# A change to a kernel

A Trainium2 kernel in raw Bass. Each change is traced through the code before it is run; then its result is given, and at the end why.

## The inputs

From the reference program:

~~~python
kernel_name = 'mk_gnn_preln_d1_gnn_r8_8262ed'
_drawn_inputs = setup_inputs
def setup_inputs(seed: int=0):
    np.random.seed(seed)
    _w = jnp.asarray
    def _rec_inputs():
        import jax
        import jax.numpy as jnp
        _gk = jax.random.key(seed)
        x = -0.0002117 + 1 * jax.random.normal(jax.random.fold_in(_gk, 1), (6250, 512), jnp.float32)
        src = jax.random.randint(jax.random.fold_in(_gk, 2), (100000,), 0, 6250, jnp.int32)
        dst = jax.random.randint(jax.random.fold_in(_gk, 3), (100000,), 0, 6250, jnp.int32)
        _o = jnp.argsort(dst, stable=True)
        src = src[_o]
        dst = dst[_o]
        return (x, src, dst)
    x, src, dst = _rec_inputs()
    def _L0_gnn_setup():
        import jax, jax.numpy as jnp
        import numpy as np
        N = 6250
        E = 20000
        D = 512
        H = 512
        NEG_SLOPE = 0.01
        def _cheb_norm(src, dst, n):
            deg = jax.ops.segment_sum(jnp.ones((src.shape[0],), jnp.float32), src, num_segments=n)
            dinv = jnp.where(deg > 0, jax.lax.rsqrt(jnp.maximum(deg, 1.0)), 0.0)
            return -dinv[src] * dinv[dst]
        def _cheb_conv(x, src, dst, norm, W0, W1, b):
            def prop(h):
                return jax.ops.segment_sum(h[src] * norm[:, None], dst, num_segments=x.shape[0])
            out = x @ W0
            tx1 = prop(x)
            out = out + tx1 @ W1
            return out + b
        def _layer_norm(x, gamma, beta, eps=1e-05):
            mu = jnp.mean(x, axis=-1, keepdims=True)
            var = jnp.mean(jnp.square(x - mu), axis=-1, keepdims=True)
            return (x - mu) * jax.lax.rsqrt(var + eps) * gamma + beta
        key = jax.random.key(seed)
        ks = jax.random.split(key, 8)
        s_in = 1.0 / np.sqrt(D)
        s_h = 1.0 / np.sqrt(H)
        x = jax.random.normal(ks[0], (N, D), jnp.float32)
        edge_index = jax.random.randint(ks[1], (2, E), 0, N, dtype=jnp.int64)
        return {'x': x, 'W1_0': jax.random.normal(ks[2], (D, H), jnp.float32) * s_in, 'W1_1': jax.random.normal(ks[3], (D, H), jnp.float32) * s_in, 'b1': jnp.zeros((H,), jnp.float32), 'gamma': jnp.ones((H,), jnp.float32), 'beta': jnp.zeros((H,), jnp.float32), 'W2_0': jax.random.normal(ks[4], (H, H), jnp.float32) * s_h, 'W2_1': jax.random.normal(ks[5], (H, H), jnp.float32) * s_h, 'b2': jnp.zeros((H,), jnp.float32), 'edge_index': edge_index}
    _L0_gnn_all = _L0_gnn_setup()
    _L0_gnn_in = {k: v for k, v in _L0_gnn_all.items() if k in ('W1_0', 'W1_1', 'b1', 'gamma', 'beta', 'W2_0', 'W2_1', 'b2')}
    del _L0_gnn_all
    return {'x': x, 'src': src, 'dst': dst, 'L0_gnn_W1_0': _L0_gnn_in['W1_0'], 'L0_gnn_W1_1': _L0_gnn_in['W1_1'], 'L0_gnn_b1': _L0_gnn_in['b1'], 'L0_gnn_gamma': _L0_gnn_in['gamma'], 'L0_gnn_beta': _L0_gnn_in['beta'], 'L0_gnn_W2_0': _L0_gnn_in['W2_0'], 'L0_gnn_W2_1': _L0_gnn_in['W2_1'], 'L0_gnn_b2': _L0_gnn_in['b2']}
def setup_inputs(seed=0):
    import zlib
    import numpy as np
    out = dict(_drawn_inputs(seed))
    spreads = {'L0_gnn_b1': (0.0, 0.1),
     'L0_gnn_gamma': (1.0, 0.2),
     'L0_gnn_beta': (0.0, 0.1),
     'L0_gnn_b2': (0.0, 0.1)}
    factors = {}
    for name, (base, spread) in spreads.items():
        noise = np.random.default_rng([zlib.crc32(name.encode()), seed]).standard_normal(out[name].shape)
        drawn = base * np.exp(spread * noise) if base else spread * noise
        out[name] = jnp.asarray(drawn.astype(out[name].dtype))
    for name, factor in factors.items():
        out[name] = (out[name] * factor).astype(out[name].dtype)
    return out
~~~

## The kernel

This version passes the check below. Parts that the changes do not touch are left out, as marked.

~~~python
from contextlib import ExitStack
import concourse.bass as bass
from concourse import mybir
F32 = mybir.dt.float32
F32R = mybir.dt.float32r
I32 = mybir.dt.int32
U32 = mybir.dt.uint32
BF16 = mybir.dt.bfloat16
ALU = mybir.AluOpType
ACT = mybir.ActivationFunctionType
AX_X = mybir.AxisListType.X
P = 128
# ... lines 13 to 15 left out
    def __init__(self, sem, base=0):
        self.sem, self.base, self.n = sem, base, 0
    def add(self, instruction):
        instruction.then_inc(self.sem, 1)
        self.n += 1
    def settle(self, engine):
        engine.wait_ge(self.sem, self.base + self.n)
def gnn_kernel(nc, x, src, dst, W10, W11, b1, gamma, beta, W20, W21, b2, out):
    N, D = x.shape
    E = src.shape[0]
    KC = D // P
    TR = 125
    NT = N // TR
    TA = 112
# ... lines 30 to 42 stand in the diff
    GROUP = SHORT + 3 * SLOTS
    S = -(-E // P)
    REST = E - (S - 1) * P
    FB = S // P
    NC = 53
    K = NC - 1
    BASE_MAX = N - P
    NEAR = N - 2 * P
    STATIC = 120
    Q = 32
    STRIPS = ((0, 5), (3, 10), (7, 14), (10, SLOTS))
    BOUNDS = ((3, False, 1), (5, True, 1), (7, False, 2), (10, True, 2), (10, False, 3), (14, True, 3))
    ROUNDS = 7
    LAST_STRIPS = ((0, 5), (1, 9), (5, 13), (9, SLOTS))
# ... lines 57 to 60 left out
    TILE_SHIFT = 22
    TILE_MUL = -(-2**TILE_SHIFT // NT)
    assert NT * TR == N and EP * EC == E and HC * HT == EC and HC % 2 == 0 and HT % 2 == 1
    assert NC % 4 == 1 and S == NC // 4 * GROUP + SLOTS and 0 < REST < P
    assert STATIC * (NC - 1) >= BASE_MAX
    for node in range(N):
        exact = node * TILE_MUL
        for near in (exact * (1 - 2.0**-23), exact * (1 + 2.0**-23)):
            assert int(near) >> TILE_SHIFT == node // NT and near < 2**31
    table = [nc.dram_tensor(f"table{n}", [N, w], F32, kind="Internal").ap() for n, w in enumerate((RW, D))]
    node_scales = nc.dram_tensor("node_scales", [N, NSC], F32, kind="Internal").ap()
    ctx = ExitStack()
    with ctx:
        def sb(name, shape, dt=F32):
            return ctx.enter_context(nc.sbuf_tensor(name, shape, dt))
        def sem(name):
            return ctx.enter_context(nc.semaphore(name))
# ... lines 78 to 80 left out
        node_rows = arena[0:TR, 0:NT * RW].rearrange("p (t n) -> p t n", n=RW)
        nodes = node_rows[:, :, 0:D]
        def room(first, count):
            return arena[:, at_rooms + first * D:at_rooms + (first + count) * D].rearrange("p (c n) -> p c n", n=D)
        rows = [arena[:, u * SLOTS * RW:(u + 1) * SLOTS * RW].rearrange("p (c n) -> p c n", n=RW) for u in range(SETS)]
        weights_2 = [room(k * KC, KC) for k in range(2)]
        bias1, bias2, gam, bet = [room(2 * KC + n, 1)[:, 0, :] for n in range(4)]
        at_own = 2 * KC + 4
# ... lines 89 to 91 left out
        gen_rows = arena[0:EP, at_rooms + ROOMS * D:]
        assert at_own + 7 == ROOMS and at_rooms + ROOMS * D + RW >= NT * RW
        hots = sb("hots", [P, 2 * SLOTS * P])
        hots_next = sb("hots_next", [P, 2 * Q])
        w_all = sb("w_all", [P, 2 * KC * D])
        weights_1 = [w_all[:, k * KC * D:(k + 1) * KC * D].rearrange("p (k n) -> p k n", n=D) for k in range(2)]
        weights = [weights_1, weights_2]
        ident = sb("ident", [P, P])
        iota_f = sb("iota_f", [P, P])
        iota_i = sb("iota_i", [P, P], I32)
        part_i = sb("part_i", [P, 1], I32)
        part_f = sb("part_f", [P, 1])
# ... lines 104 to 109 left out
        src_i = sb("src_i", [EP, EC], I32)
        dst_f = sb("dst_f", [EP, EC])
        work = sb("work", [P, 5, D])
        node_vec = sb("node_vec", [TR, 11, NT])
        scal_all = sb("scal_all", [TR, NT, NSC])
# ... lines 115 to 120 stand in the diff
        mv = sb("mv", [P, 2])
        veps = sb("veps", [P, 2])
        std = sb("std", [P, 1])
        nxt_i = sb("nxt_i", [EP, 1], I32)
        viol = sb("viol", [EP, 2])
# ... lines 126 to 128 left out
        last_edge = sb("last_edge", [1, SLOTS], I32)
        slot_edge = sb("slot_edge", [1, K // 4, GROUP], I32)
# ... lines 131 to 134 left out
        gen_idx = sb("gen_idx", [EP, 1], I32)
        gen_loc = sb("gen_loc", [EP, 1])
        counts1 = sb("counts1", [P, P])
        gen_hot = counts1[0:EP, :]
        near_f, near_m, loc_near = [sb(f"near{n}", [P, SHORT])[:, :] for n in range(3)]
        idx_near = sb("idx_near", [P, SHORT], I32)
        ids_near = sb("ids_near", [P, 3, SHORT], BF16)
        ownT, sloped, carry = [work[:, 0, :], work[:, 1, :]], work[:, 2, :], work[:, 3, :]
# ... lines 143 to 152 stand in the diff
        iota_n = sel[0:EP, 0:TR].bitcast(BF16).rearrange("p (n c) -> p n c", c=2)
# ... lines 154 to 160 stand in the diff
        hi_i, lo_f = idx_near[:, :], loc_near
        lo_hots = work[:, :, :].rearrange("p a b -> p (a b)")[:, 0:SHORT * NT].rearrange("p (c n) -> p c n", n=NT)
        first_factors = loc_all[:, S:S + SHORT]
        assert SHORT * P <= KC * D and S + SHORT <= (FB + 1) * P
        counts = [iota_i[:, :].bitcast(F32), counts1[:, :]]
        near_rows = [w_all[:, k * D:(k + 1) * D] for k in range(2)]
        iota_pairs = counts1[:, :].bitcast(BF16).rearrange("p (n c) -> p n c", c=2)
        def pair_hots(array):
            return array.bitcast(BF16)[:, 0:SHORT * P].rearrange("p (g n c) -> p g n c", n=P, c=2)
        near_dst = pair_hots(dst_rows[:, :])
        near_src = pair_hots(work[:, 3:5, :].rearrange("p a b -> p (a b)"))
        assert SHORT % 2 == 0 and SHORT * P <= 2 * (FB + 1) * P and SHORT * P <= 4 * D and NEAR == BASE_MAX - P
# ... lines 173 to 178 stand in the diff
        s_dhalf = sem("half_products_done")
        s_nstep, s_nidx, s_nhot = sem("near_steps"), sem("near_indices_ready"), sem("near_hots_ready")
        s_nsum, s_ncount, s_nrows = sem("near_counts_summed"), sem("near_counts_ready"), sem("near_rows_in")
        s_w = [sem(f"w{L}_in") for L in range(2)]
        s_vec = sem("bias_gamma_beta_in")
        s_iota = sem("iota_done")
        s_const = sem("constants_done")
        s_setup = sem("setup_steps")
        s_x = [sem(f"x_in{g}") for g in range(NG)]
# ... lines 188 to 194 stand in the diff
        s_factor, s_factor_out = sem("row_factors_ready"), sem("row_factors_out")
        s_scales, s_scal_out = sem("node_scales_ready"), sem("node_scales_out")
        s_ha, s_hd = sem("scalar_h_ready"), sem("vector_h_ready")
        s_viol, s_violsum = sem("viol_ready"), sem("viol_in_psum")
        s_base, s_basesum, s_flag = sem("base_ready"), sem("base_in_psum"), sem("flag_ready")
# ... lines 200 to 204 left out
        s_first, s_spread, s_hihot = sem("first_factor_steps"), sem("sources_spread"), sem("source_hots_ready")
        s_group, s_fac = sem("factor_groups_in_psum"), sem("first_factors_ready")
        s_tab = sem("table0_out")
        s_gath = [[sem(f"slot_rows_in{u}_{c}") for c in range(SLOTS)] for u in range(SETS)]
# ... lines 209 to 238 left out
        def first_slot(i):
            return i // 4 * GROUP + (SHORT + (i % 4 - 1) * SLOTS if i % 4 else 0)
# ... lines 241 to 247 left out
        def strips_of(i, c):
            return [t for t, (c0, c1) in enumerate(LAST_STRIPS if i == NC - 1 else STRIPS) if c0 <= c < c1]
# ... lines 250 to 253 left out
        def hot_of(n, c):
            at = (n % 2 * SLOTS + c) * P
            return hots[:, at:at + P]
        def hot_next_of(n):
            return hots_next[:, n % 2 * Q:(n % 2 + 1) * Q]
# ... lines 259 to 266 left out
        def _(sp):
            x_rows = x.rearrange("(p t) n -> p t n", t=NT)
            table_rows = table[0].rearrange("(p t) n -> p t n", t=NT)
            parts = ((0, TA), (TA, TR))
            src_rows = src.rearrange("(p c) -> p c", p=EP)
            for n0, n1 in parts:
                sp.dma_start(src_i[n0:n1, :], src_rows[n0:n1, :]).then_inc(s_src, 16)
# ... lines 274 to 283 stand in the diff
                sp.dma_start(target[0:S - 1 - FB * P, FB * P:(FB + 1) * P],
                             array[FB * P * P:(S - 1) * P].rearrange("(p c) -> p c", c=P)).then_inc(s, 16)
                sp.dma_start(target[S - 1 - FB * P:S - FB * P, FB * P:FB * P + REST],
                             array[(S - 1) * P:E].rearrange("(p c) -> p c", c=REST)).then_inc(s, 16)
            sp.wait_ge(s_setup, 3)
            for g in range(1, NG):
# ... lines 290 to 293 left out
                t0, t1 = XG[g] if g > 1 else 0, XG[g + 1]
                sp.wait_ge(s_ha, sum(t not in DVE_TILES for t in range(t1)))
                if any(t in DVE_TILES for t in range(t1)):
                    sp.wait_ge(s_hd, sum(t in DVE_TILES for t in range(t1)))
                for n0, n1 in parts:
                    sp.dma_start(table_rows[n0:n1, t0:t1, :], node_rows[n0:n1, t0:t1, :]).then_inc(s_tab, 16)
            sp.wait_ge(s_tab, 2 * 16 * (NG - 1))
            sp.wait_ge(s_factor, 1)
# ... lines 302 to 316 stand in the diff
            def load_own(L, i, scales=True):
                u = (L * NC + i) % 2
                first = first_node(i)
                sp.dma_start(own[u], table[L][bass.ds(first, P), 0:D]).then_inc(s_own[u], 16)
# ... lines 321 to 325 left out
            def store_chunk(array, i, s):
                if i == NC - 1:
                    sp.dma_start(array[BASE_MAX:N, :], stage).then_inc(s, 16)
                else:
                    sp.dma_start(array[bass.ds(first_node(i), P), :], stage).then_inc(s, 16)
            sp.wait_ge(s_base, 1)
            sp.wait_ge(s_tab, 2 * 16 * (NG - 1))
            def general(L):
                if L == 0:
                    load_weights()
                    for target, array in ((bias1, b1), (gam, gamma), (bet, beta), (bias2, b2)):
                        sp.dma_start(target, array.partition_broadcast(P)).then_inc(s_vec, 16)
                    for k, w in enumerate((W20, W21)):
                        sp.dma_start(weights[1][k], w.rearrange("(k p) n -> p k n", p=P)).then_inc(s_w[1], 16)
# ... lines 340 to 352 left out
            def layer(L):
                if L == 0:
# ... lines 355 to 359 left out
                    for target, array in ((bias1, b1), (gam, gamma), (bet, beta), (bias2, b2)):
                        sp.dma_start(target, array.partition_broadcast(P)).then_inc(s_vec, 16)
# ... lines 362 to 371 left out
                if L == 0:
                    for k, w in enumerate((W20, W21)):
                        sp.dma_start(weights[1][k], w.rearrange("(k p) n -> p k n", p=P)).then_inc(s_w[1], 16)
                array, s, s_ready = (out, s_out, s_fin) if L else (table[1], s_tab1, s_hs1)
                for i in range(NC):
# ... lines 377 to 384 left out
                    store_chunk(array, i, s)
# ... lines 386 to 394 left out
                layer(1)
                sp.wait_ge(s_out, 16 * (NC + 1))
        @block.gpsimd
# ... lines 398 to 407 stand in the diff
            pool.wait_ge(s_idx, 48)
            nc.gpsimd.tensor_copy(loc_all[:, 0:FB * P], idx_all[:, 0:FB * P]).then_inc(s_rows, 1)
            nc.gpsimd.tensor_copy(loc_all[0:S - FB * P, FB * P:], idx_all[0:S - FB * P, FB * P:]).then_inc(s_rows, 1)
            pool.wait_ge(s_tab, 2 * 16 * (NG - 1))
            pool.wait_ge(s_idxr, 2)
            for c in range(SHORT):
# ... lines 414 to 417 left out
            def general(L):
                if L == 1:
                    pool.wait_ge(s_gout, 16 * (NC + 1))
                else:
                    pool.wait_ge(s_tab, 2 * 16 * (NG - 1))
                    pool.wait_ge(s_factor_out, 48)
                with pool.Fori(0, NC) as i:
                    n = L * NC + i
                    with pool.Fori(0, EC) as e:
                        m = n * EC + e
                        pool.wait_ge(s_gmm, m + 1)
                        nc.gpsimd.tensor_copy(gen_idx[:, :], src_i[:, bass.ds(e, 1)]).then_inc(s_gidx, 1)
# ... lines 430 to 435 left out
                    pool.wait_ge(s_gmm, (n + 1) * EC + 1)
                    pool.sem_inc(s_pass, 1)
                    nc.gpsimd.inc_swdge_sem([s_ggath], [16 * EC], mode="sub")
                    pool.sem_inc(s_greset, 1)
            def layer(L):
# ... lines 441 to 445 left out
                for i in range(1 - L, NC):
# ... lines 447 to 452 left out
                    for c in range(slots_of(i)):
                        at = first_slot(i) + c
# ... lines 455 to 470 left out
        def _(act):
            with nc.allow_non_contiguous_dma(reason="single edges of the edge list"):
# ... lines 473 to 478 left out
                act.dma_start(last_edge[:, :],
                              bass.AP(dst.tensor, (S - SLOTS) * P, [[E, 1], [P, SLOTS]])).then_inc(s_bounds, 16)
                act.wait_ge(s_setup, 1)
                act.dma_start(nxt_i[0:EP - 1, :],
                              dst[EC:E].rearrange("(p c) -> p c", c=EC)[:, 0:1]).then_inc(s_nxt, 16)
            dst_lists = dst.rearrange("(p c) -> p c", p=EP)
            for n0, n1 in ((0, TA), (TA, EP)):
                act.dma_start(dst_i[n0:n1, :], dst_lists[n0:n1, :]).then_inc(s_dst, 16)
            act.wait_ge(s_const, 1)
            nc.scalar.activation(veps[:, 1:2], ones[:, :], ACT.Sqrt)
            def act_tiles(g):
                return [t for t in range(XG[g], XG[g + 1]) if t not in DVE_TILES]
            def row_sums(g):
                act.wait_ge(s_x[g], 32)
                for t in act_tiles(g):
                    last = nc.scalar.activation(nodes[:, t, :], nodes[:, t, :], ACT.Copy, accum_out=col(row_sum, t))
                last.then_inc(s_sums, 1)
# ... lines 496 to 499 left out
            def row_squares(g):
# ... lines 501 to 503 left out
                for j, t in enumerate(act_tiles(g)):
                    last = nc.scalar.activation(junk[:, j, :], nodes[:, t, :], ACT.Square, bias=col(nmean, t),
                                                accum_out=col(row_ssq, t))
                last.then_inc(s_ssq, 1)
            def row_relus(g):
                for t in act_tiles(g):
                    nc.scalar.activation(nodes[:, t, :], nodes[:, t, :], ACT.Relu, bias=col(nmean, t)).then_inc(s_ha, 1)
            row_sums(0)
            row_means(0)
            for g in range(NG):
                if g + 1 < NG:
                    row_sums(g + 1)
                row_squares(g)
                if g + 1 < NG:
                    row_means(g + 1)
                row_relus(g)
# ... lines 520 to 526 stand in the diff
            act.wait_ge(s_vdeg, 1)
            nc.scalar.activation(sqrt_veps_deg, veps_deg, ACT.Sqrt).then_inc(s_sqvdeg, 1)
            act.wait_ge(s_deg1, 1)
            nc.scalar.activation(sqdeg, deg1, ACT.Sqrt).then_inc(s_sqdeg, 1)
            nc.scalar.activation(row_std, row_veps, ACT.Sqrt).then_inc(s_sqdeg, 1)
            act.wait_ge(s_tab, 2 * 16 * (NG - 1))
            act.wait_ge(s_factor, 1)
            with nc.allow_non_contiguous_dma(reason="the factor in each row of the table"):
                act.dma_start(table[0].rearrange("(p t) n -> p t n", t=NT)[0:ACT_ROWS, :, D:RW],
# ... lines 536 to 609 left out
        def _(dve):
# ... lines 611 to 620 left out
            setup.add(nc.vector.memset(nxt_i[:, :], N))
            setup.add(nc.vector.memset(idx_all[0:S - FB * P, FB * P:], 0))
            setup.add(nc.vector.memset(dst_rows[0:S - FB * P, FB * P:], N))
            setup.add(nc.vector.memset(ones[:, :], 1.0))
            setup.add(nc.vector.memset(ones_row[:, :], 1.0))
            setup.add(nc.vector.memset(zeros_b[:, :], 0.0))
# ... lines 627 to 646 stand in the diff
            def order():
                dve.wait_ge(s_dst, 32)
                setup.add(nc.vector.tensor_copy(dst_f[:, :], dst_i))
                dve.wait_ge(s_nxt, 16)
                setup.add(nc.vector.tensor_copy(viol[:, 1:2], nxt_i[:, :]))
                setup.settle(dve)
                setup.add(nc.vector.tensor_tensor(sortcmp[:, 0:EC - 1], dst_f[:, 0:EC - 1], dst_f[:, 1:EC],
                                                  ALU.is_gt))
                setup.add(nc.vector.tensor_tensor(sortcmp[:, EC - 1:EC], dst_f[:, EC - 1:EC], viol[:, 1:2],
                                                  ALU.is_gt))
                setup.settle(dve)
                nc.vector.reduce_max(viol[:, 0:1], sortcmp, AX_X).then_inc(s_viol, 1)
            def bases():
# ... lines 660 to 669 left out
                setup.add(nc.vector.tensor_tensor(flags[:, K:2 * K - 1], end[:, 0:K - 1], after[:, 0:K - 1], ALU.is_gt))
                setup.add(nc.vector.tensor_scalar(flags[:, 2 * K - 1:3 * K - 1], begin[:, 0:K], float(BASE_MAX), None,
                                                  ALU.is_gt))
                setup.add(nc.vector.tensor_scalar(flags[:, 3 * K - 1:3 * K], begin[:, K:NC], float(BASE_MAX), None,
                                                  ALU.is_le))
                setup.add(nc.vector.tensor_scalar_min(clipped[:, 0:K], begin[:, 0:K], float(BASE_MAX)))
                setup.add(nc.vector.memset(clipped[:, K:NC], float(BASE_MAX)))
                setup.add(nc.vector.tensor_scalar(fixed, iota_f[0:1, 0:NC], float(STATIC), float(BASE_MAX), ALU.mult,
                                                  ALU.min))
                setup.settle(dve)
                setup.add(nc.vector.tensor_scalar(flags[:, 0:K], width, float(P), None, ALU.is_gt))
                dve.wait_ge(s_bounds, 32)
# ... lines 682 to 695 stand in the diff
                                                      float(BASE_MAX + strip * Q), None,
                                                      ALU.is_lt if after_it else ALU.is_ge))
                dve.wait_ge(s_violsum, 1)
                setup.add(nc.vector.tensor_copy(flags[:, 3 * K:3 * K + 1], misc_ps[0:1, 128:129]))
# ... lines 700 to 703 left out
                setup.add(nc.vector.tensor_scalar(flag_f[:, 1:2], flag_f[:, 0:1], 0.0, None, ALU.is_gt))
                setup.settle(dve)
                nc.vector.tensor_copy(flag_i[:, :], flag_f[:, 1:2]).then_inc(s_flag, 1)
                setup.add(nc.vector.scalar_tensor_tensor(out=begin, in0=fixed, scalar=flag_f[:, 1:2], in1=clipped,
                                                         op0=ALU.mult, op1=ALU.add))
                setup.settle(dve)
                nc.vector.tensor_copy(base_i[:, :], begin).then_inc(s_base, 1)
            def hist_hots(t, to, n, ids):
# ... lines 712 to 718 stand in the diff
            def tile_stats(t):
                dve.wait_ge(s_x[max(g for g in range(NG) if XG[g] <= t)], 32)
                norm.add(nc.vector.bn_stats(stats[0:TR, 0, :], nodes[:, t, :]))
            def tile_mean(t):
                norm.settle(dve)
                dve.sem_inc(s_dpass, 1)
                norm.add(nc.vector.bn_aggr(mv[0:TR, :], stats[0:TR, 0, :]))
            def tile_relu(t):
                norm.settle(dve)
                nc.vector.tensor_scalar(nodes[:, t, :], nodes[:, t, :], mv[0:TR, 0:1], 0.0, ALU.subtract,
                                        ALU.max).then_inc(s_hd, 1)
                norm.add(nc.vector.tensor_scalar(col(row_ssq, t), mv[0:TR, 1:2], float(D), None, ALU.mult))
            first = Count(s_first)
            edge_ids()
            for t in range(HT):
# ... lines 734 to 743 stand in the diff
                    dve.wait_ge(s_rows, 1)
                    first.add(nc.vector.tensor_scalar(hi_rows_i, loc_all[0:SHORT, 0:P], float(TILE_MUL), None, ALU.mult))
                    first.settle(dve)
                    first.add(nc.vector.tensor_single_scalar(hi_rows_i, hi_rows_i, TILE_SHIFT, ALU.logical_shift_right))
                    first.settle(dve)
                    first.add(nc.vector.tensor_copy(hi_rows, hi_rows_i))
            def source_hots(n):
                c0, c1 = 4 * n, min(4 * n + 4, SHORT)
                dve.wait_ge(s_spread, n + 1)
                nc.vector.tensor_scalar(hi_hots[:, c0 * P:c1 * P], spread_ps[n % 2][0:TR, 0:(c1 - c0) * P],
                                        part_f[0:TR, 0:1], None, ALU.is_equal).then_inc(s_hihot, 1)
            def second_halves():
                dve.wait_ge(s_idxr, 2)
                first.add(nc.vector.tensor_scalar(hi_i, idx_all[:, 0:SHORT], float(TILE_MUL), None, ALU.mult))
                first.settle(dve)
                first.add(nc.vector.tensor_single_scalar(hi_i, hi_i, TILE_SHIFT, ALU.logical_shift_right))
                first.settle(dve)
                first.add(nc.vector.scalar_tensor_tensor(out=lo_f, in0=hi_i, scalar=-float(NT), in1=idx_all[:, 0:SHORT],
                                                         op0=ALU.mult, op1=ALU.add))
                first.settle(dve)
                first.add(nc.vector.tensor_tensor(lo_hots, iota_f[:, 0:NT].unsqueeze(1).to_broadcast([P, SHORT, NT]),
                                                  lo_f.unsqueeze(2).to_broadcast([P, SHORT, NT]), ALU.is_equal))
            def take_factors():
                dve.wait_ge(s_group, 1)
                first.settle(dve)
                for bank, (c0, c1) in enumerate(((0, 10), (10, SHORT))):
                    first.add(nc.vector.tensor_tensor(
                        lo_hots[:, c0:c1, :], lo_hots[:, c0:c1, :],
                        spread_ps[bank][:, 0:(c1 - c0) * NT].rearrange("p (c n) -> p c n", n=NT), ALU.mult))
                first.settle(dve)
                nc.vector.reduce_sum(first_factors, lo_hots, AX_X).then_inc(s_fac, 1)
            post = Count(s_post)
            norm.settle(dve)
            dve.wait_ge(s_ssq, NG)
# ... lines 778 to 786 stand in the diff
            source_hots(1)
            order()
            source_hots(2)
# ... lines 790 to 796 stand in the diff
            post.add(nc.vector.tensor_copy(scal_all[:, :, 5], sqdeg))
            post.settle(dve)
            post.add(nc.vector.scalar_tensor_tensor(out=neg_dinv, in0=dinv, scalar=-1.0, in1=hasdeg, op0=ALU.mult,
                                                    op1=ALU.mult))
            post.add(nc.vector.tensor_scalar(scal_all[:, :, 3], dinv, SLOPE, None, ALU.mult))
            post.settle(dve)
            post.add(nc.vector.tensor_tensor(scal_all[:, :, 0], neg_dinv, row_std, ALU.mult))
            post.add(nc.vector.tensor_tensor(scal_all[:, :, 4], neg_dinv, dinv, ALU.mult))
            post.settle(dve)
# ... lines 806 to 809 left out
            post.add(nc.vector.tensor_copy(base_f[:, :], misc_ps[:, 192:192 + NC]))
            post.settle(dve)
            groups = loc_all[:, SHORT:SHORT + K // 4 * GROUP].rearrange("p (g s) -> p g s", s=GROUP)
            longs = groups[:, :, 0:3 * SLOTS].rearrange("p g (j c) -> p g j c", c=SLOTS)
            group_bases = base_f[:, 1:NC].rearrange("p (g j) -> p g j", j=4)
            for j in range(4):
                post.add(nc.vector.tensor_tensor(
                    loc_next[:, :].rearrange("p (g j) -> p g j", j=4)[:, :, j], groups[:, :, j * SLOTS],
                    base_f[:, 0:K].rearrange("p (g j) -> p g j", j=4)[:, :, j], ALU.subtract))
            post.add(nc.vector.tensor_scalar(loc_sel[:, :], part_f[:, :], base_f[:, NC - 2:NC - 1], float(BASE_MAX),
                                             ALU.add, ALU.subtract))
            post.settle(dve)
            post.add(nc.vector.tensor_tensor(longs, longs, group_bases[:, :, 0:3].unsqueeze(3).to_broadcast(
                [P, K // 4, 3, SLOTS]), ALU.subtract))
            post.add(nc.vector.tensor_tensor(groups[:, :, 3 * SLOTS:], groups[:, :, 3 * SLOTS:],
                                             group_bases[:, :, 3:4].to_broadcast([P, K // 4, SHORT]), ALU.subtract))
            post.add(nc.vector.tensor_scalar(sel[:, :], iota_f[:, :], loc_sel[:, 0:1], None, ALU.is_equal))
            post.settle(dve)
            nc.vector.tensor_scalar(loc_all[:, S - 1:S], loc_all[:, S - 1:S], float(BASE_MAX),
# ... lines 829 to 833 left out
            def hots_near(to, k):
                nc.vector.tensor_tensor(
                    to, iota_pairs.unsqueeze(1).to_broadcast([P, SHORT // 2, P, 2]),
                    ids_near[:, k, :].rearrange("p (g c) -> p g c", c=2).unsqueeze(2).to_broadcast(
                        [P, SHORT // 2, P, 2]), ALU.is_equal).then_inc(s_nhot, 1)
            def count_first():
# ... lines 840 to 846 left out
                nc.vector.scalar_tensor_tensor(out=idx_near[:, :], in0=near_f, scalar=float(NEAR), in1=near_f,
                                               op0=ALU.is_lt, op1=ALU.mult).then_inc(s_nidx, 1)
# ... lines 849 to 882 left out
            def general(L):
                with dve.Fori(0, NC) as i:
# ... lines 885 to 887 left out
                    with dve.Fori(0, EC) as e:
                        m = n * EC + e
                        dve.wait_ge(s_gmm, m + 1)
                        nc.vector.tensor_tensor(gen_loc[:, :], dst_f[:, bass.ds(e, 1)],
                                                base_f[0:EP, bass.ds(i, 1)], ALU.subtract).then_inc(s_gloc, 1)
                        dve.wait_ge(s_gloc, m + 1)
                        if L == 0:
                            dve.wait_ge(s_ggath, 16 * (e + 1))
                            nc.vector.tensor_scalar(gen_hot, iota_f[0:EP, :], gen_loc[:, 0:1],
                                                    gen_rows[:, D:D + 1], ALU.is_equal, ALU.mult).then_inc(s_ghot, 1)
                        else:
                            nc.vector.tensor_scalar(gen_hot, iota_f[0:EP, :], gen_loc[:, 0:1], None,
                                                    ALU.is_equal).then_inc(s_ghot, 1)
# ... lines 901 to 906 left out
                    if L == 0:
# ... lines 908 to 927 left out
                        nc.vector.scalar_tensor_tensor(out=stage, in0=mm, scalar=scale(i, 2), in1=sloped,
                                                       op0=ALU.mult, op1=ALU.max).then_inc(s_gfin, 1)
# ... lines 930 to 934 left out
            def conv_stats(i, u):
# ... lines 936 to 938 left out
                parts = products(i, u)
# ... lines 940 to 965 left out
            def finish1(i, u):
                for n, (mm, cols) in enumerate(products(i, u)):
# ... lines 968 to 971 left out
                    last = nc.vector.scalar_tensor_tensor(out=stage[:, cols], in0=mm, scalar=scale(i, 2),
                                                          in1=sloped[:, cols], op0=ALU.mult, op1=ALU.max)
                last.then_inc(s_hs1, 1)
            def finish2(i):
# ... lines 976 to 979 left out
                nc.vector.scalar_tensor_tensor(out=mm_ps[u][:, :], in0=mm_ps[u][:, :], scalar=scale(i, 5),
                                               in1=xin[u], op0=ALU.mult, op1=ALU.add).then_inc(s_res, 1)
# ... lines 982 to 990 left out
            def finish_last(i):
                u = (NC + i) % 2
                parts = products(i, u)
# ... lines 994 to 996 left out
                for n, (mm, cols) in enumerate(parts):
# ... lines 998 to 1001 left out
                    last = nc.vector.scalar_tensor_tensor(out=stage[:, cols], in0=mm, scalar=scale(i, 5),
                                                          in1=xin[u][:, cols], op0=ALU.mult, op1=ALU.add)
                last.then_inc(s_fin, 1)
# ... lines 1005 to 1049 left out
        def _(pe):
            def transposes(to, source):
                for k in range(KC):
                    last = nc.tensor.transpose(to[:, k * P:(k + 1) * P], source[:, k * P:(k + 1) * P], ident[:, :])
                return last
            def dense(to, source, w, start, stop):
                return dense_cols(to[:, :], bass.ds(0, D), source, w, start, stop)
            def dense_cols(to, cols, source, w, start, stop):
                for k in range(KC):
                    last = nc.tensor.matmul(to, source[:, k * P:(k + 1) * P], w[:, k, cols],
                                            start=start and k == 0, stop=stop and k == KC - 1)
                return last
            def turn(to, source):
                for b in range(FB + 1):
                    n = min(P, S - b * P)
                    last = nc.tensor.transpose(to[b // 4][:, b % 4 * P:b % 4 * P + n], source[0:n, b * P:(b + 1) * P],
                                               ident[0:n, 0:n])
                return last
# ... lines 1068 to 1078 stand in the diff
            pe.wait_ge(s_rows, 2)
            turn(src_ps, loc_all).then_inc(s_idxps, 1)
            with pe.Fori(TURN_AT // 2, HT // 2) as k:
# ... lines 1082 to 1089 stand in the diff
                for c in range(4 * n, min(4 * n + 4, SHORT)):
                    last = nc.tensor.matmul(spread_ps[n % 2][0:TR, c % 4 * P:(c % 4 + 1) * P],
                                            ident[0:SHORT, c:c + 1].to_broadcast([SHORT, TR]), hi_rows,
                                            start=True, stop=True)
                last.then_inc(s_spread, 1)
            pe.wait_ge(s_first, 3)
# ... lines 1096 to 1098 left out
            nc.tensor.matmul(misc_ps[0:1, 128:129], viol[:, 0:1], ones[0:EP, 0:1], start=True,
# ... lines 1100 to 1105 left out
            for c in range(SHORT):
                bank, at = divmod(c, 10)
                last = nc.tensor.matmul(spread_ps[bank][:, at * NT:(at + 1) * NT], hi_hots[:, c * P:(c + 1) * P],
                                        factors[:, :, 0], start=True, stop=True)
            last.then_inc(s_group, 1)
            pe.wait_ge(s_base, 1)
            nc.tensor.matmul(misc_ps[:, 192:192 + NC], ones_row[:, :], chunk_f[:, 0, :], start=True,
# ... lines 1113 to 1115 left out
            zero_row = zeros_b[:, 0:1].to_broadcast([P, D])
            def general(L):
                pe.wait_ge(s_w[L], 32)
                with pe.Fori(0, NC) as i:
# ... lines 1120 to 1122 left out
                    nc.tensor.matmul(tx_ps[0][:, :], zeros_b[:, :], zero_row, start=True, stop=False)
# ... lines 1124 to 1129 left out
                    nc.tensor.matmul(tx_ps[0][:, :], zeros_b[:, :], zero_row, start=False, stop=True).then_inc(s_gtx, 1)
# ... lines 1131 to 1137 left out
                    dense(mm_ps[0], txT, weights[L][1], False, True).then_inc(s_gd, 1)
            def count_near(k):
                pe.wait_ge(s_nhot, 2 + k)
                for c in range(SHORT):
                    last = nc.tensor.matmul(count_ps[:, k * P:(k + 1) * P], near_src[:, c // 2, :, c % 2],
                                            near_dst[:, c // 2, :, c % 2], start=c == 0, stop=c == SHORT - 1)
                last.then_inc(s_nsum, 1)
# ... lines 1145 to 1159 left out
            def strip_sum(L, i, t, c, start, stop):
                n = L * NC + i
                strip = slice(t * Q, (t + 1) * Q)
                return nc.tensor.matmul(tx_ps[n % 2][strip, :], hot_of(n, c)[:, strip], rows_of(n, c)[:, 0:D],
                                        start=start, stop=stop)
            def sums_last(L):
# ... lines 1166 to 1170 left out
                for c in range(SLOTS):
                    slot_ready(L, i, c)
                    for t in strips_of(i, c):
                        last = strip_sum(L, i, t, c, False, c == LAST_STRIPS[t][1] - 1)
                last.then_inc(s_tx, 1)
# ... lines 1176 to 1185 left out
            def dense_own(L, i):
# ... lines 1187 to 1192 left out
                for mm, cols in products(i, n % 2):
                    last = dense_cols(mm, cols, ownT[n % 2], weights[L][0], True, False)
                last.then_inc(s_do, 1)
            def sums(L, i):
# ... lines 1197 to 1200 left out
                for r in range(ROUNDS):
# ... lines 1202 to 1205 left out
                    for t in range(4):
# ... lines 1207 to 1209 left out
                        if c0 <= c < c1:
# ... lines 1211 to 1213 left out
                            last = strip_sum(L, i, t, c, c == c0, c == c1 - 1 and not (t == 3 and follows))
                if follows:
# ... lines 1216 to 1218 left out
                    last = nc.tensor.matmul(tx_ps[n % 2][P - Q:P, :], hot_next_of(n), rows_of(n + 1, 0)[:, 0:D],
                                            start=False, stop=True)
                last.then_inc(s_tx, 1)
            def dense_tx(L, i):
                n = L * NC + i
                pe.wait_ge(s_txT, n + 1)
                parts = products(i, n % 2)
                for k, (mm, cols) in enumerate(parts):
                    last = dense_cols(mm, cols, txT, weights[L][1], False, True)
                    last.then_inc(s_d1 if k == len(parts) - 1 else s_dhalf, 1)
            def layer(L):
# ... lines 1230 to 1234 left out
                pe.wait_ge(s_w[L], 32)
# ... lines 1236 to 1276 left out
~~~

## The check

Each version is built for the chip and then run in the instruction-level simulator with its race detector on. The run must end, and the outputs must be finite and agree with the reference within bounds. A version can fail by a data race, a semaphore race, a deadlock, NaN or inf, wrong values, a read of memory that it has not written, or a refusal by the build. The simulator fills memory that was never written with NaN and refuses most reads of bytes that still belong to an earlier tile.

## Change 1, to the kernel above

~~~diff
--- before.py
+++ after.py
@@ -30,13 +30,14 @@
     ACT_ROWS = 48
     XG = (0, 2) + tuple(range(5, NT, 5)) + (NT - 2, NT)
     NG = len(XG) - 1
-    DVE_TILES = (4, 9, 14, 18, 19, 23, 24, 28, 29, 33, 34, 39, 43, 44, 49)
-    DVE_AT = (1, 2, 4, 5, 6, 7, 8, 9, 10, 11, 12, 13, 14, 15, 16)
+    DVE_TILES = (4, 9, 14, 19, 24, 28, 29, 34, 39, 43, 44, 49)
+    DVE_AT = (2, 4, 6, 8, 10, 12, 13, 15, 17, 18, 19, 20)
     TURN_AT = 18
     RW = D + 2
     EP = 125
     EC = E // EP
     HC = 32
+    HR, HQ = 64, 2 * NT
     HT = EC // HC
     SLOTS = 15
     SHORT = SLOTS - 1
@@ -115,6 +116,9 @@
         factors = sb("factors", [TR, NT, RW - D])
         scal = sb("scal", [P, NC * NSC])
         ones = sb("ones", [P, 1])
+        hist_sb = sb("hist_sb", [HR, HQ])
+        halves = sb("halves", [HR, TR + 1])
+        part_half = sb("part_half", [HR, 1])
         ones_row = sb("ones_row", [1, P])
         zeros_b = sb("zeros_b", [P, P], BF16)
         stats = sb("stats", [P, 2, 6])
@@ -143,10 +147,12 @@
         (row_sum, nmean, row_ssq, row_veps, deg1, veps_deg, sqrt_veps_deg, row_std, sqdeg, hasdeg, neg_dinv) = [
             node_vec[:, n, :] for n in range(11)]
         dinv, rstd = scal_all[:, :, 2], scal_all[:, :, 1]
-        rhot = w_all[0:EP, 0:P * HC].bitcast(BF16).rearrange("p (u g n c) -> p u g n c", u=2, n=P, c=2)
+        rhot = [w_all[0:EP, u * HR * HC // 2:(u + 1) * HR * HC // 2].bitcast(BF16).rearrange(
+            "p (g n c) -> p g n c", n=HR, c=2) for u in range(2)]
         work_e = work[0:EP, :, :].rearrange("p a b -> p (a b)")
-        at_ids = NT * HC
-        qhot = work_e[:, 0:at_ids].bitcast(BF16).rearrange("p (u g n c) -> p u g n c", u=2, n=NT, c=2)
+        at_ids = HQ * HC // 2
+        qhot = [array.bitcast(BF16).rearrange("p (g n c) -> p g n c", n=HQ, c=2)
+                for array in (w_all[0:EP, KC * D:KC * D + at_ids], work_e[:, 0:at_ids])]
         r_b = work_e[:, at_ids:at_ids + EC // 2].bitcast(BF16)
         q_b = work_e[:, at_ids + EC // 2:at_ids + EC].bitcast(BF16)
         junk = hots[0:TR, :].bitcast(BF16)[:, 0:5 * D].rearrange("p (j n) -> p j n", n=D)
@@ -154,7 +160,8 @@
         scratch = work_e[:, 0:EC]
         tmp1 = scratch.bitcast(I32)
         sortcmp = scratch
-        assert 2 * P * HC // 2 <= 2 * KC * D and at_ids + EC <= 5 * D and 5 * D // 2 <= 2 * SLOTS * P
+        assert HR * HC <= KC * D and at_ids <= KC * D and at_ids + EC <= 5 * D and 5 * D // 2 <= 2 * SLOTS * P
+        assert (HR - 1) * HQ >= N > (HR - 2) * HQ and TR <= 2 * HR
         dst_i = dst_f[:, :].bitcast(I32)
         hi_rows_i, hi_rows = iota_i[0:SHORT, :], counts1[0:SHORT, :]
         hi_hots = w_all[0:TR, KC * D:KC * D + SHORT * P]
@@ -173,6 +180,7 @@
         ps = [ctx.enter_context(nc.psum_tensor(f"ps{n}", [P, 512], F32)) for n in range(8)]
         tx_ps, tr_ps, mm_ps, own_ps, half_ps = [ps[0], ps[1]], ps[2], [ps[3], ps[4]], ps[5], ps[6]
         hist_ps, misc_ps, count_ps = ps[5], ps[6], ps[7]
+        deg_ps = misc_ps[0:TR, 0:NT]
         src_ps, dst_ps, spread_ps = (ps[0], ps[1]), (ps[3], ps[4]), (ps[2], ps[7])
         s_src, s_dst, s_nxt, s_edges = sem("src_in"), sem("dst_in"), sem("nxt_in"), sem("chunk_edges_in")
         s_bounds = sem("slot_edges_in")
@@ -188,7 +196,7 @@
         s_sums, s_mean, s_ssq = sem("row_sums_ready"), sem("mean_ready"), sem("row_squares_ready")
         s_ln = sem("vector_norm_steps")
         s_hhot, s_hist = sem("hist_hots_ready"), sem("hist_hots_used")
-        s_histend = sem("hist_ready")
+        s_histend, s_histcopy, s_deg = sem("hist_ready"), sem("hist_copied"), sem("degrees_in_psum")
         s_post = sem("post_steps")
         s_vdeg, s_sqvdeg = sem("veps_deg_ready"), sem("sqrt_veps_deg_ready")
         s_deg1, s_sqdeg = sem("deg_ready"), sem("sqrt_deg_ready")
@@ -274,10 +282,6 @@
             for n0, n1 in parts:
                 sp.dma_start(nodes[n0:n1, XG[0]:XG[1], :], x_rows[n0:n1, XG[0]:XG[1], :],
                              max_dma_last_dim=4 * D).then_inc(s_x[0], 16)
-            for g in range(1, NG, 2):
-                for n0, n1 in parts:
-                    sp.dma_start(nodes[n0:n1, XG[g]:XG[g + 1], :], x_rows[n0:n1, XG[g]:XG[g + 1], :],
-                                 max_dma_last_dim=4 * D).then_inc(s_x[g], 16)
             def slot_rows(array, target, s):
                 sp.dma_start(target[:, 0:FB * P].rearrange("p (b c) -> p b c", c=P),
                              array[0:FB * P * P].rearrange("(b p c) -> p b c", p=P, c=P)).then_inc(s, 16)
@@ -302,15 +306,16 @@
             with nc.allow_non_contiguous_dma(reason="the factor in each row of the table"):
                 for n0, n1 in ((ACT_ROWS, TA), (TA, TR)):
                     sp.dma_start(table_rows[n0:n1, :, D:RW], factors[n0:n1, :, :]).then_inc(s_factor_out, 16)
-            sp.dma_start(weights[0][0], W10.rearrange("(k p) n -> p k n", p=P)).then_inc(s_w[0], 16)
             sp.wait_ge(s_scales, 1)
             sp.dma_start(node_scales.rearrange("(p t) c -> p (t c)", t=NT),
                          scal_all[:, :, :].rearrange("p t c -> p (t c)")).then_inc(s_scal_out, 16)
             def first_node(i):
                 return sp.value_load(base_i[0:1, bass.ds(i, 1)], min_val=0, max_val=BASE_MAX)
             def load_weights():
-                sp.wait_ge(s_group, 1)
-                sp.dma_start(weights[0][1], W11.rearrange("(k p) n -> p k n", p=P)).then_inc(s_w[0], 16)
+                for k, w in enumerate((W10, W11)):
+                    if k:
+                        sp.wait_ge(s_group, 1)
+                    sp.dma_start(weights[0][k], w.rearrange("(k p) n -> p k n", p=P)).then_inc(s_w[0], 16)
                 sp.wait_ge(s_scal_out, 16)
             def load_scales(u, i, first):
                 sp.dma_start(scal[:, bass.ds(i * NSC, NSC)], node_scales[bass.ds(first, P), :]).then_inc(s_own[u], 16)
@@ -398,10 +403,8 @@
         def _(pool):
             nc.gpsimd.iota(iota_i[:, :], pattern=[[1, P]], base=0, channel_multiplier=0).then_inc(s_iota, 1)
             nc.gpsimd.iota(part_i[:, :], pattern=[[1, 1]], base=0, channel_multiplier=1).then_inc(s_iota, 1)
-            for u in range(2):
-                nc.gpsimd.memset(rhot[:, u, :, TR:P, :], 0.0).then_inc(s_iota, 1)
             x_rows = x.rearrange("(p t) n -> p t n", t=NT)
-            for g in range(2, NG, 2):
+            for g in range(1, NG):
                 for n0, n1 in ((0, TA), (TA, TR)):
                     pool.dma_start(nodes[n0:n1, XG[g]:XG[g + 1], :], x_rows[n0:n1, XG[g]:XG[g + 1], :],
                                    max_dma_last_dim=4 * D).then_inc(s_x[g], 16)
@@ -520,7 +523,7 @@
             act.wait_ge(s_idxps, 1)
             nc.scalar.copy(idx_all[:, 0:4 * P], src_ps[0][:, :]).then_inc(s_idxr, 1)
             nc.scalar.copy(idx_all[:, 4 * P:S], src_ps[1][:, 0:S - 4 * P]).then_inc(s_idxr, 1)
-            act.wait_ge(s_first, 1)
+            act.wait_ge(s_first, 3)
             act.wait_ge(s_dsts, 48)
             nc.scalar.copy(loc_all[:, 0:FB * P], dst_rows[:, 0:FB * P]).then_inc(s_dstrows, 1)
             nc.scalar.copy(loc_all[0:S - FB * P, FB * P:], dst_rows[0:S - FB * P, FB * P:]).then_inc(s_dstrows, 1)
@@ -627,20 +630,24 @@
             setup.add(nc.vector.memset(factors[:, :, :], 0.0))
             setup.add(nc.vector.memset(node_rows[:, :, D:RW], 0.0))
             setup.add(nc.vector.memset(chunk_f[:, :, :], 0.0))
-            dve.wait_ge(s_iota, 4)
+            dve.wait_ge(s_iota, 2)
             setup.add(nc.vector.tensor_copy(iota_f[:, :], iota_i[:, :]))
             setup.add(nc.vector.tensor_copy(part_f[:, :], part_i[:, :]))
             setup.settle(dve)
+            setup.add(nc.vector.tensor_scalar(part_half[:, :], part_f[0:HR, :], 0.5, None, ALU.add))
+            setup.settle(dve)
+            setup.add(nc.vector.tensor_scalar(halves[:, :], iota_f[0:HR, 0:TR + 1], 0.5, part_half[:, 0:1], ALU.mult,
+                                              ALU.is_equal))
             nc.vector.tensor_scalar(ident[:, :], iota_f[:, :], part_f[:, 0:1], None,
                                     ALU.is_equal).then_inc(s_const, 1)
             def edge_ids():
                 dve.wait_ge(s_src, 32)
                 setup.add(nc.vector.tensor_scalar(tmp1, src_i[:, :], float(TILE_MUL), None, ALU.mult))
                 setup.settle(dve)
-                setup.add(nc.vector.tensor_single_scalar(tmp1, tmp1, TILE_SHIFT, ALU.logical_shift_right))
+                setup.add(nc.vector.tensor_single_scalar(tmp1, tmp1, TILE_SHIFT + 1, ALU.logical_shift_right))
                 setup.settle(dve)
                 setup.add(nc.vector.tensor_copy(r_b, tmp1))
-                setup.add(nc.vector.scalar_tensor_tensor(out=q_b, in0=tmp1, scalar=-float(NT), in1=src_i[:, :],
+                setup.add(nc.vector.scalar_tensor_tensor(out=q_b, in0=tmp1, scalar=-float(HQ), in1=src_i[:, :],
                                                          op0=ALU.mult, op1=ALU.add))
                 setup.add(nc.vector.tensor_copy(iota_n, iota_f[0:EP, 0:TR].unsqueeze(2).to_broadcast([EP, TR, 2])))
                 setup.settle(dve)
@@ -682,14 +689,11 @@
                 chunk_begin = begin[:, 0:K].rearrange("p (g j) -> p g j", j=4)
                 for n, (c, after_it, strip) in enumerate(BOUNDS):
                     broken = flags[:, 3 * K + 1 + n * K:3 * K + 1 + (n + 1) * K].rearrange("p (g j) -> p g j", j=4)
-                    edge = slot_edge[:, :, SHORT:].rearrange("p g (j c) -> p g j c", c=SLOTS)[:, :, :, c]
-                    test = ALU.is_gt if after_it else ALU.is_le
-                    setup.add(nc.vector.scalar_tensor_tensor(
-                        out=broken[:, :, 0], in0=chunk_begin[:, :, 0], scalar=float(strip * Q),
-                        in1=slot_edge[:, :, c], op0=ALU.add, op1=test))
-                    setup.add(nc.vector.scalar_tensor_tensor(
-                        out=broken[:, :, 1:4], in0=chunk_begin[:, :, 1:4], scalar=float(strip * Q),
-                        in1=edge, op0=ALU.add, op1=test))
+                    for j in range(4):
+                        at = c + (SHORT + (j - 1) * SLOTS if j else 0)
+                        setup.add(nc.vector.scalar_tensor_tensor(
+                            out=broken[:, :, j], in0=chunk_begin[:, :, j], scalar=float(strip * Q),
+                            in1=slot_edge[:, :, at], op0=ALU.add, op1=ALU.is_gt if after_it else ALU.is_le))
                 for n, (c, after_it, strip) in enumerate(LAST_BOUNDS):
                     at = 3 * K + 1 + len(BOUNDS) * K + n
                     setup.add(nc.vector.tensor_scalar(flags[:, at:at + 1], last_edge[:, c:c + 1],
@@ -712,7 +716,7 @@
                 columns = bass.ds(t * HC, HC)
                 dve.wait_ge(s_hist, t + 1)
                 nc.vector.tensor_tensor(
-                    to[:, t % 2, :, 0:n, :], iota_n[:, 0:n, :].unsqueeze(1).to_broadcast([EP, HC // 2, n, 2]),
+                    to[t % 2], iota_n[:, 0:n, :].unsqueeze(1).to_broadcast([EP, HC // 2, n, 2]),
                     ids[:, columns].rearrange("p (g c) -> p g c", c=2).unsqueeze(2).to_broadcast(
                         [EP, HC // 2, n, 2]), ALU.is_equal).then_inc(s_hhot, 1)
             norm = Count(s_ln)
@@ -734,10 +738,10 @@
                 mine = DVE_TILES[DVE_AT.index(t)] if t in DVE_AT else None
                 if mine is not None:
                     tile_stats(mine)
-                hist_hots(t, rhot, TR, r_b)
+                hist_hots(t, rhot, HR, r_b)
                 if mine is not None:
                     tile_mean(mine)
-                hist_hots(t, qhot, NT, q_b)
+                hist_hots(t, qhot, HQ, q_b)
                 if mine is not None:
                     tile_relu(mine)
                 if t == TURN_AT:
@@ -778,9 +782,11 @@
             post.add(nc.vector.tensor_scalar(row_veps, row_ssq, 1.0 / D, EPS, ALU.mult, ALU.add))
             post.settle(dve)
             dve.wait_ge(s_histend, 1)
-            nc.vector.scalar_tensor_tensor(out=veps_deg, in0=hist_ps[0:TR, 0:NT], scalar=1.0, in1=row_veps, op0=ALU.max,
+            nc.vector.tensor_copy(hist_sb[:, :], hist_ps[0:HR, 0:HQ]).then_inc(s_histcopy, 1)
+            dve.wait_ge(s_deg, 1)
+            nc.vector.scalar_tensor_tensor(out=veps_deg, in0=deg_ps, scalar=1.0, in1=row_veps, op0=ALU.max,
                                            op1=ALU.mult).then_inc(s_vdeg, 1)
-            nc.vector.tensor_scalar_max(deg1, hist_ps[0:TR, 0:NT], 1.0).then_inc(s_deg1, 1)
+            nc.vector.tensor_scalar_max(deg1, deg_ps, 1.0).then_inc(s_deg1, 1)
             dve.wait_ge(s_sqvdeg, 1)
             nc.vector.reciprocal(factors[:, :, 0], sqrt_veps_deg).then_inc(s_factor, 1)
             source_hots(0)
@@ -790,7 +796,7 @@
             source_hots(3)
             second_halves()
             bases()
-            post.add(nc.vector.tensor_scalar(hasdeg, hist_ps[0:TR, 0:NT], 0.0, None, ALU.is_gt))
+            post.add(nc.vector.tensor_scalar(hasdeg, deg_ps, 0.0, None, ALU.is_gt))
             dve.wait_ge(s_sqdeg, 2)
             post.add(nc.vector.reciprocal(dinv, sqdeg))
             post.add(nc.vector.reciprocal(rstd, row_std))
@@ -1068,11 +1074,11 @@
             def histogram(t, u):
                 pe.wait_ge(s_hhot, 2 * t + 2)
                 for c in range(HC):
-                    last = nc.tensor.matmul(hist_ps[:, 0:NT], rhot[:, u, c // 2, :, c % 2],
-                                            qhot[:, u, c // 2, :, c % 2], start=False, stop=False)
+                    last = nc.tensor.matmul(hist_ps[0:HR, 0:HQ], rhot[u][:, c // 2, :, c % 2],
+                                            qhot[u][:, c // 2, :, c % 2], start=False, stop=False)
                 last.then_inc(s_hist, 1)
             pe.wait_ge(s_const, 1)
-            nc.tensor.matmul(hist_ps[:, 0:NT], zeros_b[:, 0:P], zeros_b[:, 0:NT], start=True, stop=False)
+            nc.tensor.matmul(hist_ps[0:HR, 0:HQ], zeros_b[:, 0:HR], zeros_b[:, 0:HQ], start=True, stop=False)
             with pe.Fori(0, TURN_AT // 2) as k:
                 histogram(2 * k, 0)
                 histogram(2 * k + 1, 1)
@@ -1082,8 +1088,11 @@
                 histogram(2 * k, 0)
                 histogram(2 * k + 1, 1)
             histogram(HT - 1, 0)
-            nc.tensor.matmul(hist_ps[:, 0:NT], zeros_b[:, 0:P], zeros_b[:, 0:NT], start=False,
+            nc.tensor.matmul(hist_ps[0:HR, 0:HQ], zeros_b[:, 0:HR], zeros_b[:, 0:HQ], start=False,
                              stop=True).then_inc(s_histend, 1)
+            pe.wait_ge(s_histcopy, 1)
+            nc.tensor.matmul(deg_ps, halves[:, 1:TR + 1], hist_sb[:, 0:NT], start=True, stop=False)
+            nc.tensor.matmul(deg_ps, halves[:, 0:TR], hist_sb[:, NT:HQ], start=False, stop=True).then_inc(s_deg, 1)
             pe.wait_ge(s_dstrows, 2)
             turn(dst_ps, loc_all).then_inc(s_locps, 1)
             def spread(n):
~~~

### Trace

1. The hunks, in order.
 - Constants: `DVE_TILES` and `DVE_AT` go from 15 to 12 entries; `HR, HQ = 64, 100`.
 - Buffers: `hist_sb` [64,100], `halves` [64,126] and `part_half` [64,1] are added.
 - Views: `rhot` and `qhot` become lists of two; `at_ids = HQ * HC // 2`; the asserts change.
 - PSUM: `deg_ps = misc_ps[0:TR, 0:NT]`, in ps[6].
 - Semaphores: `s_histcopy` and `s_deg` are added.
 - SP: the odd x groups leave SP, and the W10 load moves into `load_weights`.
 - Pool: the two memsets go; all x groups 1..NG-1 are issued here.
 - ACT: the `s_first` wait goes from 1 to 3.
 - DVE setup: the `s_iota` wait goes from 4 to 2; `part_half` and `halves` are built; the shift becomes `TILE_SHIFT + 1`.
 - DVE later: `bases` loops over j; the hots use 64 and 100 columns; the histogram is copied out, and three degree reads now use `deg_ps`.
 - PE: the histogram is [64,100], and two degree matmuls follow it.

2. Tile lists. Both have 12 entries. XG = 0,2,5,10,...,45,48,50, so NG = 12. Every group keeps an ACT tile: group (48,50) keeps 48, and (45,48) now has all three. The most in one group is 4, within the 5 places of `junk`. The last `DVE_AT` is 20 < HT = 25, so all twelve tiles run. SP's waits are sums over `DVE_TILES` and follow. From these tiles `s_dpass` gets 12 increments instead of 15; its waits, if any, are left out.

3. Views. `rhot[u]` is 1024 fp32 = 2048 bf16 = 16·64·2, in w_all 0:1024 and 1024:2048. `qhot[0]` is 1600 fp32 = 3200 bf16 = 16·100·2, in w_all 2048:3648; `qhot[1]` is work 0:1600. `r_b` is 1600:2000 and `q_b` 2000:2400, inside 2560. Could `tmp1` (work 0:800) still be read when `qhot[1]` is written? `edge_ids` settles after the `q_b` computation. Closed.

4. Are all operand bytes written? Each pass writes the full [125,16,64,2] or [125,16,100,2], so no zero padding is needed and the memsets can go. `iota_n` holds 125 values, enough for 100. The `s_iota` count is then 2, matching the new wait. Buffer reuse is gated as before by `s_hist`, `t + 1`, on alternate t; the initial increments are left out.

5. Arithmetic. A shift by 23 gives node // 100, at most 62; q = src - 100·r lies in 0..99. These integers are exact in bf16. `halves[r,j]` is 1 where 0.5·j = r + 0.5, so j = 2r + 1. The slice `1:TR + 1` selects p = 2r with histogram columns 0:50; the slice `0:TR` selects p = 2r + 1 with columns 50:100. Thus deg[p,t] is the count of node 50p + t. For p = 124, r = 62 is used. The values are right.

6. PE accumulation. The zero matmul covers [0:64, 0:100] with `start=True`, and the 25·32 products follow without it over the same columns; the last zero matmul increments `s_histend`. DVE waits on that, copies to `hist_sb`, and increments `s_histcopy`; PE waits for it. `halves` is a counted setup step, and DVE settles in `edge_ids` long before that copy, so PE is ordered after it. The first degree matmul starts its group and the second adds to it. Closed.

7. Deadlock? PE now stops at `s_histcopy` before `s_dstrows`. DVE reaches the copy after `s_ssq` and `s_histend`; ACT's squares precede its `s_first` wait. ACT's wait for 3 is met by the three additions in the `TURN_AT` block, which needs `s_rows` from Pool. Pool's x loads have no wait ahead of them. No cycle shows.

8. Weights. W10 goes to w_all 0:2048, which `rhot` used. SP has passed `s_factor`, which follows `s_deg` and so the last histogram. W11 overlaps `qhot[0]` and `hi_hots`; `sp.wait_ge(s_group, 1)` stays before it. `general` calls `load_weights`; the call in `layer` is in left-out lines. `hi_hots` is written after `s_deg`, when PE has finished with `qhot[0]`. Closed on the printed lines.

9. `bases`: at j = 0 `at` is c; at j = 1 it is 14 + c; at j = 3 it is 44 + c, at most 58 < GROUP = 59. The result equals the old two-part form. SBUF grows by under 1 KiB; no sum can be formed.

10. Bank 6. `deg_ps` takes columns 0:50 of partitions 0:125. The same bank holds `misc_ps[0:1, 128:129]` and `misc_ps[:, 192:192 + NC]`, both written by PE. The Trainium skill's PSUM page states that two engines on one bank and quadrant at once raise `PSUM_COLLISION`, even at disjoint columns, and that guarding must be by bank × quadrant, not by address. Each DVE read must therefore be ordered against each PE write.

11. Reads one and two, `veps_deg` and `deg1`: they follow `dve.wait_ge(s_deg, 1)`. PE's next write to bank 6 is the viol matmul, whose operand comes from the reduce that increments `s_viol`, in `order()`. That reduce lies behind both reads, and DVE's later reciprocals pass `s_sqvdeg`, which ACT raises only after `s_vdeg`. The exact PE wait is left out, but `order()` produces its operand. PE's other work until then is in ps[2], ps[3], ps[4] and ps[7].

12. Read three, `hasdeg`:
`post.add(nc.vector.tensor_scalar(hasdeg, deg_ps, 0.0, None, ALU.is_gt))`.
It stands after `bases()`, whose last line is `nc.vector.tensor_copy(base_i[:, :], begin).then_inc(s_base, 1)`. Does it finish before PE next writes bank 6? PE has `pe.wait_ge(s_base, 1)` and directly after it `nc.tensor.matmul(misc_ps[:, 192:192 + NC], ones_row[:, :], ...`. The wait is met by the instruction in front of `hasdeg`. Nothing printed makes PE wait for the `post` increment of `hasdeg`, and `hasdeg` waits for nothing from that matmul. The viol matmul is ordered by `s_violsum`; this one is not.

13. Can they meet in time? PE's fourteen factor matmuls need `hi_hots` and `factors`, both ready before `second_halves` and `bases`, so PE has probably drained to its `s_base` wait. One increment then releases the matmul just as DVE's queue issues `hasdeg` on all four quadrants of the same bank. Before the change `hasdeg` read `hist_ps` in ps[5], which this matmul does not touch; the move to ps[6] creates the pair. The bytes do not overlap, so only a check at bank level sees it.

14. Weighing. Arithmetic, views, the handshake through `hist_sb` and the weight reload all close. The standing fault is the unordered pair on bank 6: the DVE read of `deg_ps` for `hasdeg` against PE's base broadcast matmul, both released around `s_base`. The forecast is a PSUM bank conflict; the doubt is whether the detector judges by bank or only when the two really overlap.

Verdict before the run: it fails with a data race (chance of passing: 40 in 100).

### Result

The version failed with a data race.

~~~text
PsumBankConflict: PSUM bank conflict (core 0): PE WRITE(ps6) and the earlier DVE READ(ps6) both use PSUM bank 6, partitions 0-31, and nothing orders them: the earlier instruction is DVE instruction #187 and engine PE is only synchronized with DVE instructions through #186.
Prior Instruction I-11352 : DVE TensorScalarPtr out=[dt.float32@node_vec_set+450:[[550, 125], [1, 50]]] in=[dt.float32@ps6_set:[[512, 125], [1, 50]], 0] op0=AluOpType.is_gt reverse0=False op1=AluOpType.bypass reverse1=False apply_transpose=False is_tensor_scalar_addr=False is_scalar_tensor_tensor=False is_tensor_tensor_scan=False negate_second_output=False  update:S[post_steps]++1
Current Instruction I-15726 :  PE Matmult wait:S[base_ready]>=1 out=[dt.float32@ps6_set+192:[[512, 128], [1, 53]]] in=[dt.float32@chunk_f_set:[[318, 1], [1, 53]], dt.float32@ones_row_set:[[128, 1], [1, 128]]] start_tensor_calc=True stop_tensor_calc=True tile_size=(32, 128) tile_position=(0, 0)  update:S[base_in_psum]++1
~~~

## Trying a fix

Step 12 found this fault: DVE #187, I-11352, reads `ps6` columns 0:50 for `hasdeg`; PE I-15726 writes columns 192:245 after `base_ready`, which covers only #186. The read must precede `s_viol` too, so it belongs beside `deg1`, ahead of `order()`.

~~~diff
--- before.py
+++ after.py
@@ -788,4 +788,5 @@
                                            op1=ALU.mult).then_inc(s_vdeg, 1)
             nc.vector.tensor_scalar_max(deg1, deg_ps, 1.0).then_inc(s_deg1, 1)
+            post.add(nc.vector.tensor_scalar(hasdeg, deg_ps, 0.0, None, ALU.is_gt))
             dve.wait_ge(s_sqvdeg, 1)
             nc.vector.reciprocal(factors[:, :, 0], sqrt_veps_deg).then_inc(s_factor, 1)
@@ -797,5 +798,4 @@
             second_halves()
             bases()
-            post.add(nc.vector.tensor_scalar(hasdeg, deg_ps, 0.0, None, ALU.is_gt))
             dve.wait_ge(s_sqdeg, 2)
             post.add(nc.vector.reciprocal(dinv, sqdeg))
~~~

All three `deg_ps` reads now stand behind `s_deg` and ahead of the increments of `s_viol` and `s_base`, so both later bank 6 writes are covered. `hasdeg` has its own slice of `node_vec`; the `s_post` total is unchanged, and the next printed settle still counts the read. The remaining risk is a later fault that the stop hid, likely around the moved W10 load or a left-out count. A pass is favoured. Chance of passing: 77 in 100.

The patched version passed the check.

The run confirms that the moved `hasdeg` read is ordered; the patched version was not run on a chip. It cures the fault and keeps the change whole, with `hasdeg` now queued before the reciprocal that raises `s_factor`.

"must precede `s_viol` too" is too strict: a read after `dve.wait_ge(s_violsum, 1)` and before the `s_base` increment is ordered too. "both later bank 6 writes" omits `half_ps`, also ps[6]. PE's wait before the viol matmul is left out.

## Why change 1 failed

The rule is on the Trainium skill's PSUM page: order two engines by bank and quadrant, not by address. Before the change ps[5] protected the read, since the base broadcast matmul never writes that bank.

A chip would be exposed too: if the two overlap in time, the page gives wrong data for the reader besides the error. Whether they would overlap there was not tested.

The trace in hindsight. Step 12 decided it. Step 10 supplied the bank rule, step 13 named the move from ps[5], and step 11 gave the place where the patched version puts the read.

Recounted, one remark is false: step 2 says that group (45,48) "now" has all three tiles on ACT, but the old `DVE_TILES` held none of 45, 46 and 47 either, so nothing changed there. Nothing rests on it. 16·64·2 = 2048, 16·100·2 = 3200, 14 + 30 + 14 = 58 < 59, and NG = 12 all hold.

Step 14's doubt is settled: the checker objects to an unordered pair on one bank with disjoint columns. Step 13's "probably drained" was a guess about timing and was not needed. Steps 4, 8 and 11 rested partly on left-out lines: the first `s_hist` increments, `load_weights` in `layer`, and PE's wait before the viol matmul. The patched version passed with those lines as they are.

To carry over. When a PSUM result moves into a bank shared with other results, list every access to it and check that each is ordered against every other engine's access, read or write, to that bank and quadrant; a semaphore raised by the instruction before the read does not cover it.
